# A change to a kernel

A Trainium2 kernel in raw Bass. Each change is traced through the code before it is run; then its result is given, and at the end why.

## The inputs

From the reference program:

~~~python
kernel_name = 'mk_decoder_preln_d2_seqx_r8_871e62'
~~~

The reference program's inputs, by name, type and shape:

~~~text
x: float32 [8, 56, 256]
ctx_2048: float32 [8, 1500, 256]
mask_BxS2_ik0: int32 [8, 1500]
L0_attn_qkv_w: float32 [256, 6144]
L0_attn_qkv_b: float32 [6144]
L0_attn_out_w: float32 [2048, 256]
L0_attn_out_b: float32 [256]
L0_xattn_Wq: float32 [256, 256]
L0_xattn_bq: float32 [256]
L0_xattn_Wk: float32 [256, 256]
L0_xattn_bk: float32 [256]
L0_xattn_Wv: float32 [256, 256]
L0_xattn_bv: float32 [256]
L0_xattn_Wo: float32 [256, 256]
L0_xattn_bo: float32 [256]
L0_xattn_ln_gamma: float32 [256]
L0_xattn_ln_beta: float32 [256]
L0_xattn_residual_scale: float32 []
L0_ffn_w_gate: float32 [1024, 256]
L0_ffn_w_up: float32 [1024, 256]
L0_ffn_w_down: float32 [256, 1024]
L1_attn_weight_qkv: float32 [384, 256]
L1_attn_weight_proj: float32 [256, 256]
L1_xattn_decay: float32 []
L1_xattn_W_in: float32 [256, 256]
L1_xattn_b_in: float32 [256]
L1_xattn_W_out: float32 [256, 256]
L1_xattn_b_out: float32 [256]
L1_xattn_gamma: float32 [256]
L1_xattn_beta: float32 [256]
L1_ffn_W1: float32 [1024, 256]
L1_ffn_W2: float32 [256, 1024]
~~~

## The kernel

This version passes the check below. Parts that the changes do not touch are left out, as marked.

~~~python
import math
from contextlib import ExitStack
import concourse.bass as bass
from concourse import mybir
ALU = mybir.AluOpType
ACT = mybir.ActivationFunctionType
AX = mybir.AxisListType
F32 = mybir.dt.float32
F32R = mybir.dt.float32r
BF16 = mybir.dt.bfloat16
I32 = mybir.dt.int32
P = 128
D = 256
DC = D // P
B, S = 8, 56
TOK = B * S
NT = 4
TT = TOK // NT
H0, HD0 = 16, 128
XH, XD = 16, 16
T2 = 1500
CT = 125
TPU = 4
UT = CT * TPU
UPB = T2 // UT
TPB = UPB * TPU
PAIRS = 2 * B * UPB
FF = 1024
FC = FF // P
EPS = 1e-5
ECLIP = math.exp(50.0)
MAGIC = 12582912.0
NEG = -1.0e30
QW = DC * 2 * P
HW = 4 * D + 4
HI, LO = 0, 1
PARTS = ((HI, HI), (HI, LO), (LO, HI))
PARTS0 = ((HI, HI), (LO, HI), (HI, LO))
def decoder(nc, x, ctx_t, mask, wqk, wvp, wo, hbias, mats, qkv1, proj1, gate, up, down, w1, w2, rows, single, cols,
            scal, consts, out):
    with ExitStack() as ctx:
        def sb(name, shape, dt=F32):
            return ctx.enter_context(nc.sbuf_tensor(name, shape, dt))
        def sem(name):
            return ctx.enter_context(nc.semaphore(name))
# ... lines 46 to 51 left out
        cxt = [[sb(f"cx{k}{i}", [P, 1024], F32R) for i in range(2)] for k in range(2)]
# ... lines 53 to 62 left out
        WQ, WK, WV, WO, WIN, WOUT = range(6)
        qkv1_sb = sb("qkv1_sb", [P, DC, 384])
        proj1_sb = sb("proj1_sb", [P, DC, D])
        wraw = sb("wraw", [P, 3, 2048])
        wter = sb("wter", [P, 3, 2048], BF16)
        w1_sb = wraw[:, 0, :].rearrange("p (c f) -> p c f", c=DC)
        w2_sb = wraw[:, 1, :].rearrange("p (f d) -> p f d", d=D)
        rows_sb = sb("rows_sb", [TT, 4, D])
        single_sb = sb("single_sb", [1, 2, D])
        cols_sb = sb("cols_sb", [P, 5, DC])
        scal_sb = sb("scal_sb", [P, 2])
        mask_i = sb("mask_i", [CT, B, TPB], I32)
        top = sb("top", [CT, B, TPB])
        cst = sb("cst", [P, P + P + 8 + TT + 1])
        ident = cst[:, 0:P]
# ... lines 78 to 82 left out
        ones = sb("ones", [P, P])
        magic = sb("magic", [P, 1])
        eps = sb("eps", [P, 1])
        KINDS = 8
# ... lines 87 to 125 left out
        ctxT, aT, x7T, xbe = [xnT[:, :, i * TT:(i + 1) * TT] for i in range(4)]
# ... lines 127 to 149 left out
        x5c, x5s, x6u, x7n = [[n[:, i * D:(i + 1) * D] for n in norms] for i in range(4)]
        sysb = sb("sysb", [TT, D])
        x7s = [sb(n, [P, DC, TT])[:, :, :] for n in ("x7a", "x7b")] + [x7T, x7T]
        hz0, hz1 = [qb[:, :, 4 * i:4 * i + 4, :, :].rearrange("p c b e s -> p c (b e s)") for i in range(2)]
        hz3 = kx[0][:, :, 0:4 * TT]
        hz = [hz0, hz1, hz0, hz3]
        low = sb("low", [P, 3])
        by_parity = lambda tile, n: tile.rearrange("p (c two n) -> p two c n", two=2, n=n)
        psa = ctx.enter_context(nc.psum_tensor("psa", [P, 4, 512], F32))
        psb = ctx.enter_context(nc.psum_tensor("psb", [P, 2, 512], F32))
        pst = ctx.enter_context(nc.psum_tensor("pst", [P, 2, 512], F32))
        PS = [psa[:, 0:2, :], psa[:, 2:4, :], psb, pst]
        kvb, pvb = psb[:, 0, :], psb[:, 1, :]
        T0, T1 = pst[:, 0, :], pst[:, 1, :]
        both = pst[0:TT, :, :].rearrange("p a b -> p (a b)")
        A0, A1, A2, A3 = [psa[:, i, :] for i in range(4)]
        wide = psa[0:TT, 2:4, :].rearrange("p a b -> p (a b)")
        bank_at, bank_pr, bank_x7 = (T1, T1, A2, T0), (T1, T1, A3, T1), (T1, T1, A2, T0)
        bank_h, bank_fo = ((A0, A1), (pvb, A1), (A3, A0), (A2, T1)), (pvb, A3, A1, T0)
        s_x = [sem(f"s_x{t}") for t in range(NT)]; s_const = sem("s_const"); s_rest = sem("s_rest"); s_scal = sem("s_scal"); s_mats = sem("s_mats")
        s_wff = [sem(f"s_wff{i}") for i in range(3)]; s_late = sem("s_late"); s_small = sem("s_small")
        s_w = [sem("s_w0"), sem("s_w1")]; s_wo = [sem("s_wo0"), sem("s_wo1")]; s_wv = [sem("s_wv0"), sem("s_wv1")]
        s_hb = sem("s_hb"); s_wh = sem("s_wh"); s_wl = sem("s_wl"); s_vh = sem("s_vh"); s_vl = sem("s_vl")
        s_ye = sem("s_ye"); s_yed = sem("s_yed"); s_yt = sem("s_yt")
        s_ctx = [sem("s_ctx0"), sem("s_ctx1"), sem("s_ctx2")]; s_out = sem("s_out")
        s_dve = sem("s_dve"); s_act = sem("s_act"); s_init = sem("s_init")
        s_xn = sem("s_xn"); s_xna = sem("s_xna"); s_nb = sem("s_nb"); s_rsq = sem("s_rsq"); s_xT = sem("s_xT"); s_xnT = sem("s_xnT"); s_xnTd = sem("s_xnTd")
        s_q = sem("s_q"); s_qe = sem("s_qe"); s_v = sem("s_v"); s_ve = sem("s_ve"); s_s = sem("s_s")
# ... lines 178 to 189 left out
        s_up = sem("s_up"); s_int = sem("s_int"); s_btf = sem("s_btf"); s_it = sem("s_it"); s_ite = sem("s_ite")
        s_hd = sem("s_hd"); s_q2 = sem("s_q2"); s_y2 = sem("s_y2"); s_xq2 = sem("s_xq2"); s_q2t = sem("s_q2t")
        s_q2e = sem("s_q2e"); s_dn = sem("s_dn"); s_x4n = sem("s_x4n"); s_x4t = sem("s_x4t"); s_tw = sem("s_tw")
        s_qkv = sem("s_qkv"); s_kve = sem("s_kve"); s_xb = sem("s_xb"); s_xbe = sem("s_xbe"); s_sy = sem("s_sy")
        s_sye = sem("s_sye"); s_sub = sem("s_sub"); s_e1 = sem("s_e1"); s_acc = sem("s_acc"); s_aT = sem("s_aT")
        s_ae = sem("s_ae"); s_pr = sem("s_pr"); s_x4d = sem("s_x4d"); s_x7n = sem("s_x7n"); s_x7t = sem("s_x7t")
        s_x7e = sem("s_x7e"); s_h = sem("s_h"); s_z = sem("s_z"); s_zl = sem("s_zl"); s_zh = sem("s_zh"); s_hq = sem("s_hq"); s_hg = sem("s_hg")
        s_fo = sem("s_fo"); s_fin = sem("s_fin")
        block = ctx.enter_context(nc.Block())
        @block.sync
        def _(sp):
            for t in range(2):
                sp.dma_start(xs[:, t, :], x[t * TT:(t + 1) * TT, :]).then_inc(s_x[t], 16)
            sp.dma_start(ident, consts[:, 0:P]).then_inc(s_const, 16)
            def load_qk(h):
                sp.dma_start(whd[h % 2][:, 0:QW], wqk[h]).then_inc(s_w[h % 2], 16)
            def load_v(j):
                sp.dma_start(vraw[j % 2], wvp[j].rearrange("p (c d) -> p c d", c=DC)).then_inc(s_wv[j % 2], 16)
            def load_wo(h):
                sp.dma_start(whd[h % 2][:, QW:QW + D], wo[h]).then_inc(s_wo[h % 2], 16)
            load_qk(0)
            load_v(0)
            sp.dma_start(hb[:, :, :], hbias).then_inc(s_hb, 16)
            for t in range(NT):
                sp.wait_ge(s_x[t], 16)
            load_qk(1)
            sp.dma_start(cst[:, P:], consts[:, P:]).then_inc(s_rest, 16)
            load_v(1)
            sp.wait_ge(s_wl, 1)
            load_qk(2)
            load_wo(0)
            sp.wait_ge(s_wl, 2)
            load_qk(3)
            load_wo(1)
            sp.wait_ge(s_vl, 1)
            load_v(2)
            sp.dma_start(cols_sb[:, :, :], cols).then_inc(s_mats, 16)
            sp.dma_start(single_sb[:, :, :], single).then_inc(s_small, 16)
            sp.wait_ge(s_wl, 3)
            load_qk(4)
            sp.wait_ge(s_vl, 2)
            load_v(3)
            big = ((wraw[:, 0, :], gate, s_wff[0]), (wraw[:, 1, :], up, s_wff[1]), (wraw[:, 2, :], down, s_wff[2]),
                   (mats_sb[:, :, :, :], mats, s_mats)) + tuple((ctxs[u], ctx_t[u], s_ctx[u]) for u in range(3))
            for h in range(H0 - 2):
                if h + 5 < H0:
                    sp.wait_ge(s_wl, h + 4)
                    load_qk(h + 5)
                if h % 2 and (h + 7) // 2 < H0 // 2:
                    sp.wait_ge(s_vl, (h + 5) // 2)
                    load_v((h + 7) // 2)
                sp.wait_ge(s_y, h + 1)
                load_wo(h + 2)
                if h < len(big):
                    dst, src, landed = big[h]
                    sp.dma_start(dst, src).then_inc(landed, 16)
            sp.wait_ge(s_ter, 3)
            sp.dma_start(w1_sb, w1).then_inc(s_late, 16)
            sp.dma_start(w2_sb, w2).then_inc(s_late, 16)
            sp.dma_start(qkv1_sb[:, :, :], qkv1).then_inc(s_late, 16)
            sp.dma_start(proj1_sb[:, :, :], proj1).then_inc(s_late, 16)
            for u in range(3, B * UPB):
                sp.wait_ge(s_wb, 2 * (u - 3) + 2)
                sp.dma_start(ctxs[u % 3], ctx_t[u]).then_inc(s_ctx[u % 3], 16)
            for i, t in enumerate((0, 2, 1, 3)):
                sp.wait_ge(s_fin, i + 1)
                sp.dma_start(out[t * TT:(t + 1) * TT, :], xs[:, t, :]).then_inc(s_out, 16)
            sp.wait_ge(s_out, 16 * NT)
        @block.gpsimd
        def _(pool):
            nc.gpsimd.memset(ones[:, :], 1.0).then_inc(s_init, 1)
            nc.gpsimd.memset(eps[:, :], EPS).then_inc(s_init, 1)
            nc.gpsimd.memset(magic[:, :], MAGIC).then_inc(s_init, 1)
            for i, edge in enumerate((32768.0 - MAGIC, 65535.0, 32767.0)):
                nc.gpsimd.memset(low[:, i:i + 1], edge).then_inc(s_init, 1)
            pool.wait_ge(s_nb, 1)
            pool.dma_start(scal_sb[:, :], scal.partition_broadcast(P)).then_inc(s_scal, 16)
            pool.dma_start(rows_sb[:, :, :], rows.partition_broadcast(TT)).then_inc(s_scal, 16)
            pool.dma_start(mask_i[:, :, :], mask).then_inc(s_scal, 16)
            pool.wait_ge(s_s, H0)
            for t in (0, 3):
                nc.gpsimd.memset(vu[0][:, t, :, XD:32], 1.0).then_inc(s_ones, 1)
            pool.wait_ge(s_y, H0)
            nc.gpsimd.memset(vu[0][:, 1:3, :, XD:32], 1.0).then_inc(s_ones, 1)
            nc.gpsimd.memset(vu[1][:, :, :, XD:32], 1.0).then_inc(s_ones, 1)
        @block.scalar
        def _(act):
            chain = [0]
            def root(k, t=0, n=1):
                a = k * NT + t
                act.wait_ge(s_var[k], t + n)
                if k == 2 and t == 0:
                    act.wait_ge(s_rsq, 1)
                nc.scalar.activation(lnv[:, a:a + n], mv[:, a:a + n, 1], ACT.Ln, bias=eps[0:TT, :],
                                     scale=rs2[0:TT, :] if k == 2 else 1.0).then_inc(s_act, 1)
                chain[0] += 1
                act.wait_ge(s_act, chain[0])
                nc.scalar.activation(y0[:, a:a + n], lnv[:, a:a + n], ACT.Exp, scale=-0.5).then_inc(s_rs[k], 1)
# ... lines 288 to 342 left out
            for h in range(H0):
# ... lines 344 to 361 left out
                if 2 <= h < 5:
                    if h > 2:
                        act.wait_ge(s_abs, h - 2)
                    act.wait_ge(s_wff[h - 2], 16)
                    nc.scalar.activation(wabs, wraw[:, h - 2, :], ACT.Abs, accum_out=wsum[:, h - 2:h - 1]).then_inc(s_abs, 1)
                if 6 <= h < 9:
                    if h == 6:
                        act.wait_ge(s_wr, 1)
                        act.wait_ge(s_init, 3)
                    nc.scalar.activation(wraw[:, h - 6, :], wraw[:, h - 6, :], ACT.Identity, bias=magic[:, :],
                                         scale=wscale[:, h - 6:h - 5]).then_inc(s_rnd, 1)
                if h == 13:
                    act.wait_ge(s_mats, 32)
                    act.wait_ge(s_v, H0)
                    nc.scalar.activation(wkv[HI][:, :, :, :], mats_sb[:, WK:WV + 1, :, :], ACT.Copy).then_inc(s_wkh, 1)
            def move_k(u, m, bank):
                act.wait_ge(s_kp, 2 * u + m + 1)
                if u >= 2:
                    act.wait_ge(s_qk, 2 * u - 2)
                nc.scalar.activation(kx[u % 2][:, m, :], bank[:, 0:UT], ACT.Identity, bias=cols_sb[:, 1, m:m + 1]).then_inc(s_ke, 1)
            def move_vu(u, r, bank):
                act.wait_ge(s_vp, 2 * u + r + 1)
                if u >= 2:
                    act.wait_ge(s_pv, 2 * (u - 2) + r + 1)
                nc.scalar.activation(vu[u % 2][:, 2 * r:2 * r + 2, :, 0:XD], bank[0:CT, :].rearrange("p (t h d) -> p t h d", t=2, d=XD),
                                     ACT.Copy).then_inc(s_vue, 1)
            def move_xnT(t):
                act.wait_ge(s_t1, t + 1)
                src = T0 if t else A3[:, D:D + DC * TT]
                nc.scalar.activation(xnT[:, :, t * TT:(t + 1) * TT], src[:, 0:DC * TT].rearrange("p (c t) -> p c t", c=DC), ACT.Copy).then_inc(s_c1, 1)
            move_k(0, 0, A0)
            act.wait_ge(s_y, H0)
            nc.scalar.activation(yT[:, 0, 0:TT], T0[:, 0:TT], ACT.Identity, bias=cols_sb[:, 4, 0:1]).then_inc(s_ye, 1)
            nc.scalar.activation(yT[:, 0, TT:TOK], T0[:, TT:TOK], ACT.Identity, bias=cols_sb[:, 4, 0:1]).then_inc(s_ye, 1)
            move_k(0, 1, A1)
            root(1, 0)
            act.wait_ge(s_ones, 3)
            move_vu(0, 0, kvb)
            move_xnT(0)
            move_vu(0, 1, pvb)
            act.wait_ge(s_ones, 4)
            def move_ctxT(t):
                act.wait_ge(s_cT, t + 1)
                for c in range(DC):
                    nc.scalar.activation(ctxT[:, c, :], T0[:, c * TT:(c + 1) * TT], ACT.Identity, bias=cols_sb[:, 2, c:c + 1]).then_inc(s_cTe, 1)
            def move_xqT(t):
                act.wait_ge(s_xqt, t + 1)
                nc.scalar.activation(xqT[:, :, :].rearrange("p c t -> p (c t)"), T0.bitcast(BF16)[:, 0:DC * TT], ACT.Copy).then_inc(s_xqe, 1)
            def silu(t):
                nc.scalar.preload_act_table(ACT.Silu)
# ... lines 412 to 414 left out
            def back():
                nc.scalar.preload_act_table_set("natural_log_exp_and_others")
            def move_hT(t):
                act.wait_ge(s_it, t + 1)
                nc.scalar.activation(hT[:, :, :], pst[:, :, 0:4 * TT], ACT.Copy).then_inc(s_ite, 1)
            def move_y2(t):
                act.wait_ge(s_q2, t + 1)
                nc.scalar.activation(y2, both, ACT.Identity, bias=magic[0:TT, :], scale=qs[:, 7, t:t + 1]).then_inc(s_y2, 1)
            def move_xq2T(t):
                act.wait_ge(s_q2t, t + 1)
                nc.scalar.activation(xq2T[:, :, :].rearrange("p f t -> p (f t)"), T0.bitcast(BF16)[:, 0:FC * TT], ACT.Copy).then_inc(s_q2e, 1)
# ... lines 426 to 436 left out
            def move_xbe(t):
                act.wait_ge(s_xb, t + 1)
                for m in range(DC):
                    nc.scalar.activation(xbe[:, m, :].rearrange("p (b s) -> p b s", s=S),
                                         (A0 if t == 3 else T1)[:, 2 * m:2 * m + 2].unsqueeze(2).to_broadcast([P, 2, S]), ACT.Identity,
                                         bias=binS[:, m:m + 1], scale=1.0 / T2).then_inc(s_xbe, 1)
            def move_sy(t):
                act.wait_ge(s_sy, t + 1)
                nc.scalar.activation(sysb[:, :], (A1 if t == 3 else T1)[0:TT, 0:D], ACT.Copy).then_inc(s_sye, 1)
            def softmax_exp(t):
                act.wait_ge(s_sub, t + 1)
                n = 16 * (2 * t + 2)
                nc.scalar.activation(p1[:, 0:n].rearrange("p (b k r) -> p b r k", k=4, r=4),
                                     s1[:, 0:n].rearrange("p (b r k) -> p b r k", k=4, r=4), ACT.Exp, scale=0.25).then_inc(s_e1, 1)
            def move_aT(t):
                act.wait_ge(s_aT, t + 1)
                nc.scalar.activation(aT, bank_at[t][:, 0:DC * TT].rearrange("p (c t) -> p c t", c=DC), ACT.Copy).then_inc(s_ae, 1)
            def move_x7T(t):
                act.wait_ge(s_x7t, t + 1)
                nc.scalar.activation(x7s[t], bank_x7[t][:, 0:DC * TT].rearrange("p (c t) -> p c t", c=DC), ACT.Copy).then_inc(s_x7e, 1)
            def move_h(t, half):
                act.wait_ge(s_h, 2 * t + half + 1)
                nc.scalar.activation(hz[t][:, half, :], bank_h[t][half][:, 0:4 * TT], ACT.Identity, bias=magic[:, :], scale=10.0).then_inc(s_z, 1)
            def floor_h(t):
                if t == 0:
                    act.wait_ge(s_init, 6)
                act.wait_ge(s_z, 2 * t + 2)
                nc.scalar.activation(hz[t], hz[t], ACT.Relu, bias=low[:, 0:1]).then_inc(s_zl, 1)
            def gelu(t):
                act.wait_ge(s_hq, 2 * t + 2)
                nc.scalar.activation(hz[t][:, :, :], hz[t][:, :, :], ACT.Gelu_apprx_tanh, scale=0.1 if t < 2 else 1.0).then_inc(s_hg, 2)
            def early(t, o):
                if o == 1:
                    move_ctxT(t)
                if o == 2:
                    root(3, t)
                if o == 3:
                    move_xqT(t)
                if o == 10:
                    move_tw(t)
                if o == 11:
                    move_xbe(t)
                if o == 16:
                    root(6, t)
                if o == 18:
                    move_x7T(t)
# ... lines 483 to 569 left out
            nc.scalar.activation(kv1[:, :, 6:8, :].rearrange("p k b e -> p b k e"),
                                 pvb[0:TT, 0:D].rearrange("p (b k e) -> p b k e", b=2, k=2), ACT.Copy).then_inc(s_kve, 1)
            root(6, 2)
            move_xbe(3)
            act.wait_ge(s_zl, 2)
            nc.scalar.activation(hz[1], hz[1], ACT.Relu, bias=low[:, 1:2], scale=-1.0).then_inc(s_zh, 1)
            act.wait_ge(s_var[6], 3)
            move_sy(3)
            nc.scalar.preload_act_table(ACT.Gelu_apprx_tanh)
            gelu(0)
            act.wait_ge(s_zh, 1)
            nc.scalar.activation(hz[1], hz[1], ACT.Identity, bias=low[:, 2:3], scale=-1.0).then_inc(s_hq, 2)
            gelu(1)
            back()
            softmax_exp(3)
            root(7, 2)
            move_x7T(2)
            move_h(2, 0)
# ... lines 588 to 591 left out
            back()
            root(5, 3)
            root(6, 3)
            root(7, 3)
            nc.scalar.preload_act_table(ACT.Gelu_apprx_tanh)
            move_x7T(3)
            for half in range(2):
                move_h(3, half)
            for half in range(2):
                act.wait_ge(s_hq, 7 + half)
                nc.scalar.activation(hz3[:, half, :], hz3[:, half, :], ACT.Gelu_apprx_tanh).then_inc(s_hg, 1)
        @block.vector
        def _(dve):
            chain = [0]
            def link(ins):
                chain[0] += 1
                ins.then_inc(s_dve, 1)
                dve.wait_ge(s_dve, chain[0])
# ... lines 610 to 630 left out
            def col(tile, k, t):
                return tile[:, k * NT + t:k * NT + t + 1]
            def mean(k, t):
                return mv[:, k * NT + t, 0:1]
# ... lines 635 to 645 left out
            def rest_qk(h):
                dve.wait_ge(s_wh, h + 1)
                nc.vector.tensor_tensor(cq[LO][h % 2], whd[h % 2][:, 0:QW], cq[HI][h % 2].bitcast(F32), ALU.subtract).then_inc(s_wl, 1)
            def rest_v(j):
                dve.wait_ge(s_vh, j + 1)
                nc.vector.tensor_tensor(wkv[LO][:, j % 2, :, :], vraw[j % 2], wkv[HI][:, j % 2, :, :].bitcast(F32), ALU.subtract).then_inc(s_vl, 1)
# ... lines 652 to 668 left out
            def remainder(u):
                dve.wait_ge(s_ch, u + 1)
                nc.vector.tensor_tensor(cx[LO][u % 2][:, :, :], ctxs[u % 3], cx[HI][u % 2][:, :, :].bitcast(F32), ALU.subtract).then_inc(s_cx, 1)
            def prepare(h):
                if h == 3:
                    dve.wait_ge(s_scal, 48)
                    link(nc.vector.tensor_copy(top[:, :, :], mask_i[:, :, :]))
                    link(nc.vector.tensor_scalar(top[:, :, :], top[:, :, :], 0.5, ECLIP - 1.0 / ECLIP, ALU.is_gt, ALU.mult))
                    link(nc.vector.tensor_scalar_add(top[:, :, :], top[:, :, :], 1.0 / ECLIP))
                if h == 4:
                    dve.wait_ge(s_kd, 1)
                    dve.wait_ge(s_init, 3)
                    link(nc.vector.tensor_scalar_add(kdec[:, 1:2], kdec[:, 0:1], 1.0))
                    link(nc.vector.reciprocal(kdec[:, 2:3], kdec[:, 1:2]))
                    link(nc.vector.tensor_tensor_scan(cw[:, :], kdec[:, 2:3].to_broadcast([P, T2]), ones[:, 0:1].to_broadcast([P, T2]), 0.0,
                                                      ALU.mult, ALU.add))
                if h == 7:
                    link(nc.vector.reduce_sum(sumc[:, :], cw[:, :], AX.X))
                    dve.wait_ge(s_mats, 32)
                    link(nc.vector.tensor_scalar(binS[:, :], cols_sb[:, 3, :], sumc[:, :], 1.0 / T2, ALU.mult, ALU.mult))
                if h == 6:
                    link(nc.vector.tensor_scalar(rsc[:, :], scal_sb[:, 0:1], 0.0, 0.3, ALU.max, ALU.min))
                    link(nc.vector.tensor_scalar(hrs2[:, :], rsc[:, :], rsc[:, :], -0.5, ALU.mult, ALU.mult))
                    nc.vector.tensor_tensor(rs2[:, :], rsc[:, :], rsc[:, :], ALU.mult).then_inc(s_rsq, 1)
                    link(nc.vector.tensor_scalar_mul(rows_sb[:, 0, :], rows_sb[:, 0, :], rsc[0:TT, :]))
                if 9 <= h < 12:
                    n = h - 9
                    dve.wait_ge(s_rnd, n + 1)
                    nc.vector.tensor_scalar(wraw[:, n, :], wraw[:, n, :], MAGIC + 1.0, MAGIC - 1.0, ALU.min, ALU.max).then_inc(s_tc, 1)
                    dve.wait_ge(s_tc, n + 1)
                    nc.vector.tensor_scalar(wter[:, n, :], wraw[:, n, :], -MAGIC, 1.0, ALU.add, ALU.mult).then_inc(s_ter, 1)
# ... lines 700 to 744 left out
                    nc.vector.reciprocal(wscale[:, :], wmean[:, :]).then_inc(s_wr, 1)
                    dve.wait_ge(s_wr, 1)
                    link(nc.vector.tensor_scalar_mul(wm128[:, :], wmean[:, :], 1.0 / 128))
                prepare(h)
                if h == 14:
                    remainder(0)
            remainder(1)
            dve.wait_ge(s_y, H0)
            nc.vector.tensor_scalar_add(yT[:, 1, 0:TT], T1[:, 0:TT], cols_sb[:, 4, 1:2]).then_inc(s_yed, 1)
            nc.vector.tensor_scalar_add(yT[:, 1, TT:TOK], T1[:, TT:TOK], cols_sb[:, 4, 1:2]).then_inc(s_yed, 1)
            def normalise1(t):
                dve.wait_ge(s_yt, t + 1)
                nc.vector.tensor_tensor(xs[:, t, :], xs[:, t, :], (T1 if t else A3)[0:TT, 0:D], ALU.add).then_inc(s_xs1, 1)
                dve.wait_ge(s_xs1, t + 1)
                moments(1, t, xs[:, t, :])
            def finish1(t):
                polish(1, t)
                nc.vector.tensor_scalar(xn[:, t, :], xs[:, t, :], mean(1, t), col(rs, 1, t), ALU.subtract, ALU.mult).then_inc(s_n1, 1)
                dve.wait_ge(s_n1, t + 1)
            def spread_q(t):
# ... lines 765 to 771 left out
            def add_beta(t):
                link(nc.vector.tensor_tensor(xs[:, t, :], xs[:, t, :], rows_sb[:, 1, :], ALU.add))
# ... lines 774 to 793 left out
            def take_raw(b):
                dve.wait_ge(s_pv, 2 * UPB * (b + 1))
                dve.wait_ge(s_ct, b // 2) if b >= 2 else None
                nc.vector.tensor_copy(craw[:, :, (b % 2) * S:(b % 2 + 1) * S], pvb[:, 0:4 * S].rearrange("p (g s) -> p g s", g=4)).then_inc(s_ce, 1)
# ... lines 798 to 852 left out
            def quantise_hidden(t):
                dve.wait_ge(s_y2, t + 1)
                nc.vector.tensor_scalar(xq2, y2, MAGIC + 127.0, -MAGIC, ALU.min, ALU.add).then_inc(s_xq2, 1)
# ... lines 856 to 860 left out
            def normalise4(t):
                polish(4, t)
                nc.vector.tensor_scalar(x4n, xs[:, t, :], mean(4, t), col(rs, 4, t), ALU.subtract, ALU.mult).then_inc(s_x4n, 1)
# ... lines 864 to 867 left out
            def total(t, b0, b1):
                link(nc.vector.tensor_reduce(out=s1[:, 16 * b0:16 * b1], in_=prod[:, b0 * D:b1 * D].rearrange("p (m d) -> p m d", d=16),
                                             axis=AX.X, op=ALU.add))
# ... lines 871 to 917 left out
            def add_normalised(t):
                polish(6, t)
                link(nc.vector.scalar_tensor_tensor(out=xs[:, t, :], in0=x6u[t], scalar=col(rs, 6, t), in1=xs[:, t, :], op0=ALU.mult, op1=ALU.add))
                moments(7, t, xs[:, t, :])
            def normalise7(t):
                polish(7, t)
                nc.vector.tensor_scalar(x7n[t], xs[:, t, :], mean(7, t), col(rs, 7, t), ALU.subtract, ALU.mult).then_inc(s_x7n, 1)
            def clip_hidden(t, half):
                dve.wait_ge(s_z, 2 * t + half + 1)
                link(nc.vector.tensor_scalar(hz[t][:, half, :], hz[t][:, half, :], MAGIC + 32767.0, MAGIC - 32768.0, ALU.min, ALU.max))
                nc.vector.tensor_scalar(hz[t][:, half, :], hz[t][:, half, :], -MAGIC, 0.1, ALU.add, ALU.mult).then_inc(s_hq, 1)
            def last_add(t):
                dve.wait_ge(s_fo, (1, 3, 2, 4)[t])
                nc.vector.tensor_tensor(xs[:, t, :], xs[:, t, :], bank_fo[t][0:TT, 0:D], ALU.add).then_inc(s_fin, 1)
            def early(t, o):
                if o == 1:
                    divide(t)
                if o == 2:
                    centre_delta(t)
                    add_delta(t)
                if o == 6:
                    butterfly(t, 1)
                    butterfly(t, 2)
                if o == 10:
                    normalise4(t)
                if o == 11:
                    score(t)
                if o == 12:
                    weights(t)
                    attend(t)
                    gather(t)
                if o == 16:
                    add_summary(t)
                if o == 17:
                    normalise7(t)
# ... lines 953 to 1053 left out
            add_proj(3)
            add_summary(3)
            add_normalised(3)
            last_add(2)
            normalise7(3)
            last_add(1)
            clip_hidden(3, 0)
            clip_hidden(3, 1)
            last_add(3)
        @block.tensor
        def _(pe):
            def turn_xn():
                for t in range(NT):
                    if t < 2:
# ... lines 1068 to 1102 left out
            def output(h):
                pe.wait_ge(s_wo[h % 2], 16 * (h // 2) + 16)
                pe.wait_ge(s_oe, h + 1)
                for m in range(DC):
                    last = nc.tensor.matmul(pst[:, m, 0:TOK], whd[h % 2][:, QW + m * P:QW + (m + 1) * P], oT[:, :], start=(h == 0), stop=(h == H0 - 1))
                last.then_inc(s_y, 1)
# ... lines 1109 to 1140 left out
            for h in range(H0 - 1):
# ... lines 1142 to 1148 left out
                if h == 5:
                    pe.wait_ge(s_abs, 3)
                    pe.wait_ge(s_mask, 7)
                    nc.tensor.matmul(PS[1][:, 1, 448:451], ones[:, :], wsum[:, :], start=True, stop=True).then_inc(s_tot, 1)
            def project_k(u, m, bank):
                pe.wait_ge(s_cx, u + 1)
                for a, b in PARTS:
                    for c in range(DC):
                        last = nc.tensor.matmul(bank[:, 0:UT], wkv[a][:, 0, c, m * P:(m + 1) * P], cx[b][u % 2][:, c, :],
                                                start=(a == b and c == 0), stop=(a == LO and c == DC - 1))
                last.then_inc(s_kp, 1)
            def project_vu(u, r, bank):
                pe.wait_ge(s_cx, u + 1)
                for t in range(2):
                    a0 = (2 * r + t) * CT
                    for a, b in PARTS:
                        for c in range(DC):
                            last = nc.tensor.matmul(bank[0:CT, t * D:(t + 1) * D], cx[b][u % 2][:, c, a0:a0 + CT], wkv[a][:, 1, c, :],
                                                    start=(a == b and c == 0), stop=(a == LO and c == DC - 1))
                last.then_inc(s_vp, 1)
            def turn_x1(t):
                pe.wait_ge(s_n1, t + 1)
                dst = T0 if t else A3[:, D:]
                for c in range(DC):
                    last = nc.tensor.transpose(dst[:, c * TT:(c + 1) * TT], xn[:, t, c * P:(c + 1) * P], ident[0:TT, 0:TT])
                last.then_inc(s_t1, 1)
            def project_q(t):
                pe.wait_ge(s_c1, t + 1)
                dst = T0[:, DC * TT:2 * DC * TT] if t else A2[:, 0:DC * TT]
                for m in range(DC):
                    for c in range(DC):
                        last = nc.tensor.matmul(dst[:, m * TT:(m + 1) * TT], mats_sb[:, WQ, c, m * P:(m + 1) * P], xnT[:, c, t * TT:(t + 1) * TT],
                                                start=(c == 0), stop=(c == DC - 1))
                last.then_inc(s_qx, 1)
            def turn_y(t):
                pe.wait_ge(s_ye, 1 + (t > 0))
                pe.wait_ge(s_yed, 1 + (t > 0))
                dst = T1 if t else A3
                for c in range(DC):
                    last = nc.tensor.transpose(dst[0:TT, c * P:(c + 1) * P], yT[:, c, t * TT:(t + 1) * TT], ident)
                last.then_inc(s_yt, 1)
            turn_pn(H0 - 1)
            attended0(H0 - 1)
            pe.wait_ge(s_wkv, 1)
            project_k(0, 0, A0)
            output(H0 - 1)
            project_k(0, 1, A1)
            pe.wait_ge(s_mask, H0)
            turn_y(0)
            project_vu(0, 0, kvb)
            turn_x1(0)
            pe.wait_ge(s_mats, 32)
            project_q(0)
            project_vu(0, 1, pvb)
            def scores(pp):
                u, r = pp // 2, pp % 2
                pe.wait_ge(s_ke, 2 * u + 2)
                pe.wait_ge(s_qb, 4 * (u // (2 * UPB)) + 4)
                if pp == 0:
                    pe.wait_ge(s_vue, 2)
                if pp:
                    pe.wait_ge(s_ex, pp)
                for t in range(2):
                    a0 = (2 * r + t) * CT
                    for c in range(DC):
                        for g in range(4):
# ... lines 1215 to 1218 left out
                last.then_inc(s_qk, 1)
            def weighted_values(pp):
                u, r = pp // 2, pp % 2
                first = pp % (2 * UPB) == 0
                if first and pp:
                    pe.wait_ge(s_ce, u // UPB)
                pe.wait_ge(s_vue, 2 * u + r + 1)
                for t in range(2):
                    pe.wait_ge(s_clip, 2 * pp + t + 1)
                    for q in range(4):
                        for i in range(4):
                            c, g, e = q // 2, 2 * (q % 2) + i // 2, i % 2
                            a0 = t * 224 + c * 112 + e * S
                            last = nc.tensor.matmul(pvb[32 * i:32 * i + 32, q * S:(q + 1) * S],
                                                    vu[u % 2][:, 2 * r + t, 4 * q + i, :], ex[pp % 2][:, g, a0:a0 + S],
                                                    start=(first and t == 0 and q == 0), stop=False, skip_group_check=True,
                                                    tile_position=(0, 32 * i))
                last.then_inc(s_pv, 1)
            def turn_context(t):
                pe.wait_ge(s_ce, 2 * t + 2)
                if t:
                    pe.wait_ge(s_tw, 3 * t)
                for g in range(4):
                    last = nc.tensor.transpose(T0[0:TT, g * P:(g + 1) * P], craw[:, g, :], ident)
                last.then_inc(s_ct, 1)
            def turn_divided(t):
                pe.wait_ge(s_cn, t + 1)
                for c in range(DC):
                    last = nc.tensor.transpose(T0[:, c * TT:(c + 1) * TT], cn[:, c * P:(c + 1) * P], ident[0:TT, 0:TT])
                last.then_inc(s_cT, 1)
            def project_o(t):
                pe.wait_ge(s_cTe, 2 * t + 2)
                if t == 0:
                    pe.wait_ge(s_small, 16)
                nc.tensor.matmul(T0[0:TT, 0:D], ones[0:1, 0:TT], single_sb[0:1, 0, :], start=True, stop=False)
                for c in range(DC):
                    last = nc.tensor.matmul(T0[0:TT, 0:D], ctxT[:, c, :], mats_sb[:, WO, c, :], start=False, stop=(c == DC - 1))
                last.then_inc(s_dl, 1)
            def turn_xq(t):
                pe.wait_ge(s_xq, t + 1)
                for c in range(DC):
# ... lines 1260 to 1317 left out
            def project_in(t):
                pe.wait_ge(s_kve, 2 * t + 2)
                pe.wait_ge(s_ws, 2 * t + 2)
                for m in range(DC):
                    for c in range(DC):
                        last = nc.tensor.matmul(T1[:, 2 * m:2 * m + 2], mats_sb[:, WIN, c, m * P:(m + 1) * P], wbar[:, c, 2 * t:2 * t + 2],
                                                start=(c == 0), stop=(c == DC - 1))
                last.then_inc(s_xb, 1)
            def project_out(t):
                pe.wait_ge(s_xbe, 2 * t + 2)
                nc.tensor.matmul(T1[0:TT, 0:D], ones[0:1, 0:TT], single_sb[0:1, 1, :], start=True, stop=False)
                for c in range(DC):
                    last = nc.tensor.matmul(T1[0:TT, 0:D], xbe[:, c, :], mats_sb[:, WOUT, c, :], start=False, stop=(c == DC - 1))
                last.then_inc(s_sy, 1)
            def turn_attended(t):
                pe.wait_ge(s_acc, t + 1)
                pe.wait_ge(s_sye, t + 1)
# ... lines 1335 to 1342 left out
            def turn_x7(t):
                pe.wait_ge(s_x7n, t + 1)
                if t < 2:
                    pe.wait_ge(s_int, t + 2)
                for c in range(DC):
                    last = nc.tensor.transpose(bank_x7[t][:, c * TT:(c + 1) * TT], x7n[t][:, c * P:(c + 1) * P], ident[0:TT, 0:TT])
                last.then_inc(s_x7t, 1)
            def hidden(t, half):
                if half == 0:
                    pe.wait_ge(s_x7e, t + 1)
                if t == 0:
                    pe.wait_ge(s_ex, PAIRS)
                elif t == 1:
                    pe.wait_ge(s_ce, B) if half == 0 else pe.wait_ge(s_z, 2)
                for f in range(4):
                    for c in range(DC):
                        last = nc.tensor.matmul(bank_h[t][half][:, f * TT:(f + 1) * TT], w1_sb[:, c, (4 * half + f) * P:(4 * half + f + 1) * P], x7s[t][:, c, :],
                                                start=(c == 0), stop=(c == DC - 1))
                last.then_inc(s_h, 1)
            def early(t, o):
                if o == 1:
                    turn_divided(t)
                if o == 3:
                    turn_xq(t)
                if o == 5:
                    gate_up(t, 1)
                if o == 7:
                    hadamard(t)
                if o == 9:
                    down_proj(t)
                if o == 10:
                    turn_x4(t)
                if o == 11:
                    project_in(t)
                if o == 13:
                    project_attended(t)
                if o == 18:
                    turn_x7(t)
# ... lines 1381 to 1397 left out
            def keep_warm(n):
                for _ in range(n):
                    nc.tensor.matmul(kvb, identb[:, :], wter[:, 0, 0:512], start=True, stop=True)
# ... lines 1401 to 1455 left out
            def hidden_part(t, half):
                pe.wait_ge(s_hg, 2 * t + 1 + half)
                for f in range(4 * half, 4 * half + 4):
                    last = nc.tensor.matmul(bank_fo[t][0:TT, 0:D], hz[t][:, half, (f % 4) * TT:(f % 4 + 1) * TT], w2_sb[:, f, :],
                                            start=(f == 0), stop=(f == FC - 1))
                if half:
                    last.then_inc(s_fo, 1)
            scores(PAIRS - 2)
            weighted_values(PAIRS - 3)
            turn_x4(2)
            scores(PAIRS - 1)
            project_qkv(2)
            weighted_values(PAIRS - 2)
            weighted_values(PAIRS - 1)
            turn_context(3)
            nc.tensor.matmul(A3[0:TT, 0:D], ones[0:1, 0:TT], single_sb[0:1, 0, :], start=True, stop=False)
            turn_divided(3)
            project_in(2)
            keep_warm(1)
            pe.wait_ge(s_cTe, 8)
            for c in range(DC):
                last = nc.tensor.matmul(A3[0:TT, 0:D], ctxT[:, c, :], mats_sb[:, WO, c, :], start=False, stop=(c == DC - 1))
# ... lines 1478 to 1524 left out
                    last = nc.tensor.matmul(A0[:, 2 * m:2 * m + 2], mats_sb[:, WIN, c, m * P:(m + 1) * P], wbar[:, c, 6:8],
                                            start=(c == 0), stop=(c == DC - 1))
            last.then_inc(s_xb, 1)
            keep_warm(2)
            pe.wait_ge(s_z, 4)
            pe.wait_ge(s_xbe, 8)
            nc.tensor.matmul(A1[0:TT, 0:D], ones[0:1, 0:TT], single_sb[0:1, 1, :], start=True, stop=False)
            for c in range(DC):
                last = nc.tensor.matmul(A1[0:TT, 0:D], xbe[:, c, :], mats_sb[:, WOUT, c, :], start=False, stop=(c == DC - 1))
            last.then_inc(s_sy, 1)
            keep_warm(12)
            pe.wait_ge(s_kve, 7)
            hidden_part(0, 0)
# ... lines 1538 to 1549 left out
            hidden_part(2, 1)
            pe.wait_ge(s_z, 6)
            hidden_part(1, 0)
            hidden_part(1, 1)
            keep_warm(4)
            turn_x7(3)
            keep_warm(1)
            hidden(3, 0)
            hidden(3, 1)
            keep_warm(2)
            hidden_part(3, 0)
            hidden_part(3, 1)
def kernel(**inputs):
    import numpy as np
    import concourse.bacc as bacc
    from concourse.bass_utils import run_bass_kernel_spmd
    a = {k: np.asarray(v) for k, v in inputs.items()}
    def chunks(w):
        return w.reshape(-1, 128, w.shape[1]).transpose(1, 0, 2)
    def column(v):
        return v.reshape(-1, 128).T
# ... lines 1571 to 1574 left out
    bias = a["L0_attn_qkv_b"].reshape(3, 16, 128).transpose(2, 1, 0)
# ... lines 1576 to 1595 left out
    arrays = {
# ... lines 1597 to 1607 left out
        "gate": chunks(a["L0_ffn_w_gate"].T).reshape(128, 2048),
        "up": chunks(a["L0_ffn_w_up"].T).reshape(128, 2048),
        "down": chunks(a["L0_ffn_w_down"].T).reshape(128, 2048),
        "w1": chunks(a["L1_ffn_W1"].T),
        "w2": chunks(a["L1_ffn_W2"].T),
        "rows": np.stack([a["L0_xattn_ln_gamma"], a["L0_xattn_ln_beta"], a["L1_xattn_gamma"], a["L1_xattn_beta"]]),
        "single": np.stack([a["L0_xattn_bo"], a["L1_xattn_b_out"]])[None],
        "cols": np.stack([column(a[n]) for n in ("L0_xattn_bq", "L0_xattn_bk", "L0_xattn_bv", "L1_xattn_b_in", "L0_attn_out_b")], axis=1),
        "scal": np.stack([a["L0_xattn_residual_scale"], a["L1_xattn_decay"]]),
        "consts": consts,
    }
    nc = bacc.Bacc("TRN2", target_bir_lowering=False, num_devices=1)
    sent, args = {}, []
    for name, v in arrays.items():
        v = np.ascontiguousarray(v)
        sent[name + "_dram"] = v
        args.append(nc.dram_tensor(name + "_dram", v.shape, mybir.dt.from_np(v.dtype), kind="ExternalInput").ap())
    out = nc.dram_tensor("out_dram", (448, 256), F32, kind="ExternalOutput").ap()
# ... lines 1626 to 1629 left out
~~~

## The check

Each version is built for the chip and then run in the instruction-level simulator with its race detector on. The run must end, and the outputs must be finite and agree with the reference within bounds. A version can fail by a data race, a semaphore race, a deadlock, NaN or inf, wrong values, a read of memory that it has not written, or a refusal by the build. The simulator fills memory that was never written with NaN and refuses most reads of bytes that still belong to an earlier tile. The race detector takes semaphore waits and drains, with what follows from them, as order. Queue order serves between TensorE's matmuls and transposes, except in the row-tile case below; on another engine it does not order a compute instruction's write after an earlier compute instruction's read, whatever the distance. It also counts as data races, when nothing orders them, two engines on one PSUM bank and 32-partition quadrant, reads included; two matmuls from different row tiles of one tiling mode into one bank and quadrant; and two Pool instructions in which different Q7 cores both read or both write the same 16 partitions, the cores being counted from each operand's start partition. A wait on an engine's compute instruction covers its earlier compute instructions. Most reads of SBUF or PSUM bytes last written under another tensor's name are refused, padding included.

## Change 1, to the kernel above

~~~diff
--- before.py
+++ after.py
@@ -68,7 +68,10 @@
         w1_sb = wraw[:, 0, :].rearrange("p (c f) -> p c f", c=DC)
         w2_sb = wraw[:, 1, :].rearrange("p (f d) -> p f d", d=D)
         rows_sb = sb("rows_sb", [TT, 4, D])
-        single_sb = sb("single_sb", [1, 2, D])
+        single_sb = sb("single_sb", [2, 2 * D])
+        bias2 = sb("bias2", [2, 2 * D], F32R)
+        bias_hi = cxt[LO][1][0:2, 0:2 * D]
+        minus = sb("minus", [2, TT], F32R)
         cols_sb = sb("cols_sb", [P, 5, DC])
         scal_sb = sb("scal_sb", [P, 2])
         mask_i = sb("mask_i", [CT, B, TPB], I32)
@@ -153,6 +156,7 @@
         hz0, hz1 = [qb[:, :, 4 * i:4 * i + 4, :, :].rearrange("p c b e s -> p c (b e s)") for i in range(2)]
         hz3 = kx[0][:, :, 0:4 * TT]
         hz = [hz0, hz1, hz0, hz3]
+        quarter = [hz3[:, k // 2, (k % 2) * 2 * TT:(k % 2 + 1) * 2 * TT] for k in range(4)]
         low = sb("low", [P, 3])
         by_parity = lambda tile, n: tile.rearrange("p (c two n) -> p two c n", two=2, n=n)
         psa = ctx.enter_context(nc.psum_tensor("psa", [P, 4, 512], F32))
@@ -165,9 +169,10 @@
         A0, A1, A2, A3 = [psa[:, i, :] for i in range(4)]
         wide = psa[0:TT, 2:4, :].rearrange("p a b -> p (a b)")
         bank_at, bank_pr, bank_x7 = (T1, T1, A2, T0), (T1, T1, A3, T1), (T1, T1, A2, T0)
-        bank_h, bank_fo = ((A0, A1), (pvb, A1), (A3, A0), (A2, T1)), (pvb, A3, A1, T0)
+        bank_quarter = (A2, A0, T1, pvb)
+        bank_h, bank_fo = ((A0, A1), (pvb, A1), (A3, A0)), (pvb, A3, A1, T0)
         s_x = [sem(f"s_x{t}") for t in range(NT)]; s_const = sem("s_const"); s_rest = sem("s_rest"); s_scal = sem("s_scal"); s_mats = sem("s_mats")
-        s_wff = [sem(f"s_wff{i}") for i in range(3)]; s_late = sem("s_late"); s_small = sem("s_small")
+        s_wff = [sem(f"s_wff{i}") for i in range(3)]; s_late = sem("s_late"); s_small = sem("s_small"); s_bh = sem("s_bh"); s_b2 = sem("s_b2")
         s_w = [sem("s_w0"), sem("s_w1")]; s_wo = [sem("s_wo0"), sem("s_wo1")]; s_wv = [sem("s_wv0"), sem("s_wv1")]
         s_hb = sem("s_hb"); s_wh = sem("s_wh"); s_wl = sem("s_wl"); s_vh = sem("s_vh"); s_vl = sem("s_vl")
         s_ye = sem("s_ye"); s_yed = sem("s_yed"); s_yt = sem("s_yt")
@@ -193,7 +198,7 @@
         s_qkv = sem("s_qkv"); s_kve = sem("s_kve"); s_xb = sem("s_xb"); s_xbe = sem("s_xbe"); s_sy = sem("s_sy")
         s_sye = sem("s_sye"); s_sub = sem("s_sub"); s_e1 = sem("s_e1"); s_acc = sem("s_acc"); s_aT = sem("s_aT")
         s_ae = sem("s_ae"); s_pr = sem("s_pr"); s_x4d = sem("s_x4d"); s_x7n = sem("s_x7n"); s_x7t = sem("s_x7t")
-        s_x7e = sem("s_x7e"); s_h = sem("s_h"); s_z = sem("s_z"); s_zl = sem("s_zl"); s_zh = sem("s_zh"); s_hq = sem("s_hq"); s_hg = sem("s_hg")
+        s_x7e = sem("s_x7e"); s_h = sem("s_h"); s_z = sem("s_z"); s_zl = sem("s_zl"); s_zh = sem("s_zh"); s_z1 = sem("s_z1"); s_hq = sem("s_hq"); s_hg = sem("s_hg")
         s_fo = sem("s_fo"); s_fin = sem("s_fin")
         block = ctx.enter_context(nc.Block())
         @block.sync
@@ -224,7 +229,7 @@
             sp.wait_ge(s_vl, 1)
             load_v(2)
             sp.dma_start(cols_sb[:, :, :], cols).then_inc(s_mats, 16)
-            sp.dma_start(single_sb[:, :, :], single).then_inc(s_small, 16)
+            sp.dma_start(single_sb[:, :], single.partition_broadcast(2)).then_inc(s_small, 16)
             sp.wait_ge(s_wl, 3)
             load_qk(4)
             sp.wait_ge(s_vl, 2)
@@ -374,6 +379,11 @@
                     act.wait_ge(s_mats, 32)
                     act.wait_ge(s_v, H0)
                     nc.scalar.activation(wkv[HI][:, :, :, :], mats_sb[:, WK:WV + 1, :, :], ACT.Copy).then_inc(s_wkh, 1)
+                    act.wait_ge(s_init, 3)
+                    act.wait_ge(s_small, 16)
+                    act.wait_ge(s_q, 2 * H0)
+                    nc.scalar.activation(minus[:, :], ones[0:2, 0:TT], ACT.Copy, scale=-1.0).then_inc(s_bh, 1)
+                    nc.scalar.activation(bias_hi, single_sb[:, :], ACT.Copy).then_inc(s_bh, 1)
             def move_k(u, m, bank):
                 act.wait_ge(s_kp, 2 * u + m + 1)
                 if u >= 2:
@@ -393,10 +403,10 @@
             act.wait_ge(s_y, H0)
             nc.scalar.activation(yT[:, 0, 0:TT], T0[:, 0:TT], ACT.Identity, bias=cols_sb[:, 4, 0:1]).then_inc(s_ye, 1)
             nc.scalar.activation(yT[:, 0, TT:TOK], T0[:, TT:TOK], ACT.Identity, bias=cols_sb[:, 4, 0:1]).then_inc(s_ye, 1)
-            move_k(0, 1, A1)
             root(1, 0)
             act.wait_ge(s_ones, 3)
             move_vu(0, 0, kvb)
+            move_k(0, 1, A1)
             move_xnT(0)
             move_vu(0, 1, pvb)
             act.wait_ge(s_ones, 4)
@@ -463,7 +473,10 @@
                 act.wait_ge(s_z, 2 * t + 2)
                 nc.scalar.activation(hz[t], hz[t], ACT.Relu, bias=low[:, 0:1]).then_inc(s_zl, 1)
             def gelu(t):
-                act.wait_ge(s_hq, 2 * t + 2)
+                if t == 1:
+                    act.wait_ge(s_z1, 1)
+                else:
+                    act.wait_ge(s_hq, 2 if t == 0 else 4)
                 nc.scalar.activation(hz[t][:, :, :], hz[t][:, :, :], ACT.Gelu_apprx_tanh, scale=0.1 if t < 2 else 1.0).then_inc(s_hg, 2)
             def early(t, o):
                 if o == 1:
@@ -573,12 +586,12 @@
             move_xbe(3)
             act.wait_ge(s_zl, 2)
             nc.scalar.activation(hz[1], hz[1], ACT.Relu, bias=low[:, 1:2], scale=-1.0).then_inc(s_zh, 1)
+            act.wait_ge(s_zh, 1)
+            nc.scalar.activation(hz[1], hz[1], ACT.Identity, bias=low[:, 2:3], scale=-1.0).then_inc(s_z1, 1)
             act.wait_ge(s_var[6], 3)
             move_sy(3)
             nc.scalar.preload_act_table(ACT.Gelu_apprx_tanh)
             gelu(0)
-            act.wait_ge(s_zh, 1)
-            nc.scalar.activation(hz[1], hz[1], ACT.Identity, bias=low[:, 2:3], scale=-1.0).then_inc(s_hq, 2)
             gelu(1)
             back()
             softmax_exp(3)
@@ -595,11 +608,21 @@
             root(7, 3)
             nc.scalar.preload_act_table(ACT.Gelu_apprx_tanh)
             move_x7T(3)
-            for half in range(2):
-                move_h(3, half)
-            for half in range(2):
-                act.wait_ge(s_hq, 7 + half)
-                nc.scalar.activation(hz3[:, half, :], hz3[:, half, :], ACT.Gelu_apprx_tanh).then_inc(s_hg, 1)
+            def move_quarter(k):
+                act.wait_ge(s_h, 7 + k)
+                nc.scalar.activation(quarter[k], bank_quarter[k][:, 0:2 * TT], ACT.Identity,
+                                     bias=magic[:, :], scale=10.0).then_inc(s_z, 1)
+            def gelu_quarter(k):
+                act.wait_ge(s_hq, 5 + k)
+                nc.scalar.activation(quarter[k], quarter[k], ACT.Gelu_apprx_tanh).then_inc(s_hg, 1)
+            move_quarter(0)
+            move_quarter(1)
+            gelu_quarter(0)
+            move_quarter(2)
+            gelu_quarter(1)
+            move_quarter(3)
+            gelu_quarter(2)
+            gelu_quarter(3)
         @block.vector
         def _(dve):
             chain = [0]
@@ -748,6 +771,11 @@
                 prepare(h)
                 if h == 14:
                     remainder(0)
+                if h == 15:
+                    dve.wait_ge(s_bh, 2)
+                    nc.vector.scalar_tensor_tensor(out=bias2[:, :], in0=bias_hi.bitcast(F32), scalar=ident[0:2, 1:2], in1=single_sb[:, :],
+                                                   op0=ALU.mult, op1=ALU.subtract).then_inc(s_b2, 1)
+                    dve.wait_ge(s_b2, 1)
             remainder(1)
             dve.wait_ge(s_y, H0)
             nc.vector.tensor_scalar_add(yT[:, 1, 0:TT], T1[:, 0:TT], cols_sb[:, 4, 1:2]).then_inc(s_yed, 1)
@@ -1057,8 +1085,10 @@
             last_add(2)
             normalise7(3)
             last_add(1)
-            clip_hidden(3, 0)
-            clip_hidden(3, 1)
+            for k in range(4):
+                dve.wait_ge(s_z, 7 + k)
+                link(nc.vector.tensor_scalar(quarter[k], quarter[k], MAGIC + 32767.0, MAGIC - 32768.0, ALU.min, ALU.max))
+                nc.vector.tensor_scalar(quarter[k], quarter[k], -MAGIC, 0.1, ALU.add, ALU.mult).then_inc(s_hq, 1)
             last_add(3)
         @block.tensor
         def _(pe):
@@ -1157,15 +1187,16 @@
                         last = nc.tensor.matmul(bank[:, 0:UT], wkv[a][:, 0, c, m * P:(m + 1) * P], cx[b][u % 2][:, c, :],
                                                 start=(a == b and c == 0), stop=(a == LO and c == DC - 1))
                 last.then_inc(s_kp, 1)
-            def project_vu(u, r, bank):
+            def project_vu(u, r, bank, tiles=(0, 1)):
                 pe.wait_ge(s_cx, u + 1)
-                for t in range(2):
+                for t in tiles:
                     a0 = (2 * r + t) * CT
                     for a, b in PARTS:
                         for c in range(DC):
                             last = nc.tensor.matmul(bank[0:CT, t * D:(t + 1) * D], cx[b][u % 2][:, c, a0:a0 + CT], wkv[a][:, 1, c, :],
                                                     start=(a == b and c == 0), stop=(a == LO and c == DC - 1))
-                last.then_inc(s_vp, 1)
+                if 1 in tiles:
+                    last.then_inc(s_vp, 1)
             def turn_x1(t):
                 pe.wait_ge(s_n1, t + 1)
                 dst = T0 if t else A3[:, D:]
@@ -1192,10 +1223,11 @@
             pe.wait_ge(s_wkv, 1)
             project_k(0, 0, A0)
             output(H0 - 1)
-            project_k(0, 1, A1)
+            project_vu(0, 0, kvb, (0,))
             pe.wait_ge(s_mask, H0)
             turn_y(0)
-            project_vu(0, 0, kvb)
+            project_vu(0, 0, kvb, (1,))
+            project_k(0, 1, A1)
             turn_x1(0)
             pe.wait_ge(s_mats, 32)
             project_q(0)
@@ -1204,8 +1236,6 @@
                 u, r = pp // 2, pp % 2
                 pe.wait_ge(s_ke, 2 * u + 2)
                 pe.wait_ge(s_qb, 4 * (u // (2 * UPB)) + 4)
-                if pp == 0:
-                    pe.wait_ge(s_vue, 2)
                 if pp:
                     pe.wait_ge(s_ex, pp)
                 for t in range(2):
@@ -1249,8 +1279,8 @@
             def project_o(t):
                 pe.wait_ge(s_cTe, 2 * t + 2)
                 if t == 0:
-                    pe.wait_ge(s_small, 16)
-                nc.tensor.matmul(T0[0:TT, 0:D], ones[0:1, 0:TT], single_sb[0:1, 0, :], start=True, stop=False)
+                    pe.wait_ge(s_b2, 1)
+                nc.tensor.matmul(T0[0:TT, 0:D], minus[:, :], bias2[:, 0:D], start=True, stop=False)
                 for c in range(DC):
                     last = nc.tensor.matmul(T0[0:TT, 0:D], ctxT[:, c, :], mats_sb[:, WO, c, :], start=False, stop=(c == DC - 1))
                 last.then_inc(s_dl, 1)
@@ -1325,7 +1355,7 @@
                 last.then_inc(s_xb, 1)
             def project_out(t):
                 pe.wait_ge(s_xbe, 2 * t + 2)
-                nc.tensor.matmul(T1[0:TT, 0:D], ones[0:1, 0:TT], single_sb[0:1, 1, :], start=True, stop=False)
+                nc.tensor.matmul(T1[0:TT, 0:D], minus[:, :], bias2[:, D:2 * D], start=True, stop=False)
                 for c in range(DC):
                     last = nc.tensor.matmul(T1[0:TT, 0:D], xbe[:, c, :], mats_sb[:, WOUT, c, :], start=False, stop=(c == DC - 1))
                 last.then_inc(s_sy, 1)
@@ -1468,7 +1498,7 @@
             weighted_values(PAIRS - 2)
             weighted_values(PAIRS - 1)
             turn_context(3)
-            nc.tensor.matmul(A3[0:TT, 0:D], ones[0:1, 0:TT], single_sb[0:1, 0, :], start=True, stop=False)
+            nc.tensor.matmul(A3[0:TT, 0:D], minus[:, :], bias2[:, 0:D], start=True, stop=False)
             turn_divided(3)
             project_in(2)
             keep_warm(1)
@@ -1528,7 +1558,7 @@
             keep_warm(2)
             pe.wait_ge(s_z, 4)
             pe.wait_ge(s_xbe, 8)
-            nc.tensor.matmul(A1[0:TT, 0:D], ones[0:1, 0:TT], single_sb[0:1, 1, :], start=True, stop=False)
+            nc.tensor.matmul(A1[0:TT, 0:D], minus[:, :], bias2[:, D:2 * D], start=True, stop=False)
             for c in range(DC):
                 last = nc.tensor.matmul(A1[0:TT, 0:D], xbe[:, c, :], mats_sb[:, WOUT, c, :], start=False, stop=(c == DC - 1))
             last.then_inc(s_sy, 1)
@@ -1554,11 +1584,19 @@
             keep_warm(4)
             turn_x7(3)
             keep_warm(1)
-            hidden(3, 0)
-            hidden(3, 1)
-            keep_warm(2)
-            hidden_part(3, 0)
-            hidden_part(3, 1)
+            pe.wait_ge(s_x7e, 4)
+            for f in range(FC):
+                for c in range(DC):
+                    last = nc.tensor.matmul(bank_quarter[f // 2][:, (f % 2) * TT:(f % 2 + 1) * TT], w1_sb[:, c, f * P:(f + 1) * P], x7T[:, c, :],
+                                            start=(c == 0), stop=(c == DC - 1))
+                if f % 2:
+                    last.then_inc(s_h, 1)
+            for f in range(FC):
+                if f % 2 == 0:
+                    pe.wait_ge(s_hg, 7 + f // 2)
+                last = nc.tensor.matmul(bank_fo[3][0:TT, 0:D], quarter[f // 2][:, (f % 2) * TT:(f % 2 + 1) * TT], w2_sb[:, f, :],
+                                        start=(f == 0), stop=(f == FC - 1))
+            last.then_inc(s_fo, 1)
 def kernel(**inputs):
     import numpy as np
     import concourse.bacc as bacc
@@ -1611,7 +1649,7 @@
         "w1": chunks(a["L1_ffn_W1"].T),
         "w2": chunks(a["L1_ffn_W2"].T),
         "rows": np.stack([a["L0_xattn_ln_gamma"], a["L0_xattn_ln_beta"], a["L1_xattn_gamma"], a["L1_xattn_beta"]]),
-        "single": np.stack([a["L0_xattn_bo"], a["L1_xattn_b_out"]])[None],
+        "single": np.concatenate([a["L0_xattn_bo"], a["L1_xattn_b_out"]]),
         "cols": np.stack([column(a[n]) for n in ("L0_xattn_bq", "L0_xattn_bk", "L0_xattn_bv", "L1_xattn_b_in", "L0_attn_out_b")], axis=1),
         "scal": np.stack([a["L0_xattn_residual_scale"], a["L1_xattn_decay"]]),
         "consts": consts,
~~~

### Trace

1. Hunks in order.
- `single_sb` becomes [2, 512]; `bias2` [2, 512] F32R, `minus` [2, 112] F32R and the view `bias_hi` of `cxt[LO][1]` are new.
- `quarter`, `bank_quarter = (A2, A0, T1, pvb)`; `bank_h` loses its fourth pair. New semaphores `s_bh`, `s_b2`, `s_z1`.
- SP loads `single` by `partition_broadcast(2)`.
- ScalarE at h == 13 makes `minus` and `bias_hi`; `move_k(0, 1, A1)` goes behind `move_vu(0, 0, kvb)`.
- `gelu` waits change; the `Identity` on `hz[1]` moves up and increments `s_z1`.
- ScalarE and VectorE tails work by quarters.
- VectorE at h == 15 makes `bias2`.
- TensorE: `project_vu(0, 0)` is split, `project_k(0, 1)` moves later, `scores` loses `s_vue, 2`, four bias matmuls use `minus`/`bias2`, and the last FF runs by quarters.
- Host: `single` is now 1-D, 512 long.

2. Bias arithmetic. `ident[0:2, 1:2]` is column 1 of the identity, so 0 on partition 0 and 1 on partition 1. `bias2` is in0*scalar - in1: row 0 gives -b, rounded to F32R as -hi; row 1 gives hi - b = -lo. With `minus` = -1 on both rows, the K=2 matmul gives hi + lo. Columns 0:D hold `bo` and D:2D hold `b_out`, matching the `np.concatenate` order and the four uses. Both matmul operands are F32R; M is 112 and N is 256, within one bank. The accumulation is fp32 in PSUM, and the following fp32 matmuls carry start=False. The values hold.

3. Who writes those bytes first? `single_sb` is one DMA of [2, 512], and ScalarE waits `s_small, 16`. `ones` is the first Pool memset, and ScalarE waits `s_init, 3`. `ident` on VectorE has no direct `s_const` wait in the printed lines. VectorE waits `s_bh, 2`, ScalarE before that waited `s_q, 2 * H0`, and TensorE's transposes through `ident` in `turn_xn` precede the q projections. The wait ahead of those transposes is left out, but they cannot be ordered after the load without it. The chain therefore covers `ident`. Operands of the VectorE instruction all start at partition 0, so the different-quadrant hang that the Trainium skill describes in its Vector engine page cannot arise.

4. Are `bias_hi` bytes free? `cxt[LO][1]` backs `x0[LO]` and `cx[LO][1]` (the view lines are left out). The last earlier write is then that of `x0[LO]`, and its readers are the q/k and v matmuls of all heads; `s_q` at 32 fits two increments per head, and the line just above waits `s_v, H0`. The next write is `remainder(1)`, after `dve.wait_ge(s_b2, 1)`, which ends VectorE's own read. The tensor name is one throughout. No overlap is left.

5. Could `act.wait_ge(s_q, 2 * H0)` at h == 13 block for ever? It needs the split of head 15 on ScalarE, `rest_qk(15)` on VectorE, and the projection on TensorE, all without ScalarE's h = 14. The exact leads sit in lines 344 to 361, 700 to 744 and 1142 to 1148, which are left out. The printed evidence: `load_qk(15)` is issued at SP's h = 10 behind `s_wl` 14 and `s_y` 10, both reachable with ScalarE at 13. The line just above already waits `s_v, H0`, so the v side runs at least two heads ahead. VectorE's own wait is at h == 15, behind `remainder(0)`. No printed cycle exists, though this stays the least visible point.

6. `bias2` readers: `project_o(0)` waits `s_b2, 1`; `minus` is covered since VectorE waited `s_bh, 2`. The other three bias matmuls come later on TensorE, so one wait serves.

7. Start of cross attention. TensorE: k(0,0) to A0, output(15), vu tile 0 to kvb, wait `s_mask`, `turn_y(0)` to A3, vu tile 1, k(0,1) to A1, `turn_x1(0)`. The start flag of tile 1 clears bits of kvb, not data, and tile 0 is complete. `s_vp` increments only with tile 1. Is kvb free before `s_mask` reaches 16? The masked scores seem to use psa (`PS[1]` with `s_mask, 7`). The users of psb inside the heads are unprinted; `output(15)` waits `s_oe, 16`, behind the attention of head 15, so its bank traffic ahead of that is over. Nothing printed contradicts it.

8. ScalarE order: `root(1, 0)` needs `turn_y(0)`, which needs only `s_ye`/`s_yed` 1, already issued. `move_vu(0, 0)` needs `s_vp` 1, `move_k(0, 1)` needs `s_kp` 2, and both are produced before TensorE's `turn_x1(0)` wait. There is no cycle.

9. Removed `pe.wait_ge(s_vue, 2)`. It kept pvb safe from `weighted_values(0)`, which itself waits only `s_vue` 1. Does anything else order that write after `move_vu(0, 1, pvb)`? `weighted_values(0)` waits `s_clip, 1`; the clip works on exponentials, which ScalarE issues behind `move_vu(0, 1, pvb)`. A wait on a later ScalarE instruction covers the earlier one, so pvb is safe. For kvb, `s_ke` 2 now comes from `move_k(0, 1)`, queued behind `move_vu(0, 0, kvb)`, so its read is covered too.

10. `s_hq` recount. Without ScalarE's +2: t=0 gives 2, t=2 gives 4, quarters give 5 to 8. `gelu(0)` waits 2, `gelu(2)` 4, `gelu_quarter(k)` 5+k. `gelu(1)` waits `s_z1`, produced after `s_zh` 1. `s_hg` is 2, 4, 6, then 7 to 10; TensorE waits `7 + f // 2`. `s_h` and `s_z` are 6 before the tail, then 7 to 10, matching `7 + k`.

11. Quarter indices: k=0 gives 0:224 of half 0, k=1 224:448, k=2 and 3 the same in half 1. f = 0..7 maps to quarter f // 2, columns (f % 2)*112. `x7T` is `x7s[3]`, awaited by `s_x7e, 4`.

12. Banks of the quarters. A2: `move_x7T(2)` preceded `hidden(2)`. A0: `move_h(2, 1)` is covered by `s_z, 6`. T1: `add_proj(3)` on VectorE precedes `normalise7(3)`, awaited in `turn_x7(3)`. pvb: SP's output order 0, 2, 1, 3 places `last_add(0)` before `last_add(2)`, hence before `normalise7(3)`. `last_add(1)` reads A3, which no quarter uses. `last_add(3)` reads T0, whose earlier reader `move_x7T(3)` is done at `s_x7e` 4. No bank is shared by two engines at once.

13. Tail progress: VectorE's `last_add(1)` needs `s_fo` 3, issued by TensorE ahead of `turn_x7(3)`. Then q0, q1, gelu 0 and so on alternate with VectorE needing only `s_z` 7+k. The final f increments `s_fo` to 4. The link between the two VectorE passes orders the in-place writes.

14. Growth is 2496 bytes per partition; the total cannot be formed. Weighing: no fault follows from the printed lines. The riskiest access is `weighted_values(0)` on pvb, closed by `pe.wait_ge(s_clip, 2 * pp + t + 1)`; the residual doubt is the `s_q` wait of step 5. The forecast is a pass.

Verdict before the run: it passes the check (chance of passing: 80 in 100).

### Result

The version passed the check. It also gave the right result on a Trainium2 chip.

## Why change 1 passed

A near version failed with a data race:

~~~text
PsumBankConflict: PSUM bank conflict (core 0): Activation READ(psa) and the earlier PE WRITE(psa) both use PSUM bank 2, partitions 0-31, and nothing orders them: the earlier instruction is PE instruction #4247 and engine Activation is only synchronized with PE instructions through #4243.
Prior Instruction I-8010 :  PE Matmult out=[dt.float32@psa_set+1360:[[2048, 128], [1, 112]]] in=[dt.float32@xnT_set+672:[[896, 128], [1, 112]], dt.float32@wraw_set+1408:[[6144, 128], [1, 128]]] start_tensor_calc=False stop_tensor_calc=True tile_size=(128, 128) tile_position=(0, 0)  update:S[s_h]++1
[cut]
~~~

From that version to this one:

~~~diff
--- before.py
+++ after.py
@@ -170,5 +170,6 @@
         wide = psa[0:TT, 2:4, :].rearrange("p a b -> p (a b)")
         bank_at, bank_pr, bank_x7 = (T1, T1, A2, T0), (T1, T1, A3, T1), (T1, T1, A2, T0)
-        bank_h, bank_fo = ((A0, A1), (pvb, A1), (A3, A0), (A2, T1)), (pvb, A3, A1, T0)
+        bank_quarter = (A2, A0, T1, pvb)
+        bank_h, bank_fo = ((A0, A1), (pvb, A1), (A3, A0)), (pvb, A3, A1, T0)
         s_x = [sem(f"s_x{t}") for t in range(NT)]; s_const = sem("s_const"); s_rest = sem("s_rest"); s_scal = sem("s_scal"); s_mats = sem("s_mats")
         s_wff = [sem(f"s_wff{i}") for i in range(3)]; s_late = sem("s_late"); s_small = sem("s_small"); s_bh = sem("s_bh"); s_b2 = sem("s_b2")
@@ -610,5 +611,5 @@
             def move_quarter(k):
                 act.wait_ge(s_h, 7 + k)
-                nc.scalar.activation(quarter[k], bank_h[3][k // 2][:, (k % 2) * 2 * TT:(k % 2 + 1) * 2 * TT], ACT.Identity,
+                nc.scalar.activation(quarter[k], bank_quarter[k][:, 0:2 * TT], ACT.Identity,
                                      bias=magic[:, :], scale=10.0).then_inc(s_z, 1)
             def gelu_quarter(k):
@@ -1587,5 +1588,5 @@
             for f in range(FC):
                 for c in range(DC):
-                    last = nc.tensor.matmul(bank_h[3][f // 4][:, (f % 4) * TT:(f % 4 + 1) * TT], w1_sb[:, c, f * P:(f + 1) * P], x7T[:, c, :],
+                    last = nc.tensor.matmul(bank_quarter[f // 2][:, (f % 2) * TT:(f % 2 + 1) * TT], w1_sb[:, c, f * P:(f + 1) * P], x7T[:, c, :],
                                             start=(c == 0), stop=(c == DC - 1))
                 if f % 2:
~~~

The fragile place is the last FF, now read out by quarters. `move_quarter(k)` waits only `s_h, 7 + k`, so ScalarE reads quarter k while TensorE is free to write quarter k + 1. `bank_quarter = (A2, A0, T1, pvb)` keeps this right, because each quarter has a PSUM bank of its own.

In the near version `bank_h[3]` was `(A2, T1)`, and `f // 4` put f = 0 to 3 in A2, which is psa bank 2. The message names matmul #4247: output +1360 is 1024 + 336, and `w1` offset 1408 is 1024 + 384, hence f = 3, c = 1. That is the last matmul of quarter 1, and it raises `s_h` to 8. ScalarE is synchronised only through #4243, four matmuls earlier, the end of quarter 0. The reader is therefore likely `move_quarter(0)`, whose wait is 7. Its columns 0:224 do not overlap 224:448.

The deciding rule, in the message and on the Trainium skill's PSUM page, is that two engines may not use one bank and quadrant at once, reads included, whatever the columns. The kernel before this change also used A2 and T1, but there `move_h(3, half)` waited for the whole half, which had one bank to itself (448 of its 512 columns). The near version on a chip: not run.

The trace in hindsight. The forecast was right. Step 12 decided it with "No bank is shared by two engines at once"; it cleared each bank's earlier users, but never spelled out that ScalarE reads quarter k while TensorE writes quarter k + 1, the very risk the near version hit. Steps 3, 4, 5, 7 and 9 rested on left-out lines: `turn_xn`, the views of `cxt`, the increments of `s_q`, the users of psb inside the heads, and the exponentials; step 12 also on `add_proj`. The passing run settles that the `s_q, 2 * H0` wait of step 5 does not deadlock, and that the checker finds no race on `bias_hi` or after the removed `s_vue` wait.

To carry over. When a PSUM result is handed over in smaller pieces, check that the piece being read and the piece still being written by another engine lie in different banks (or 32-partition quadrants); disjoint columns of one bank are not enough.
